# A change to a kernel

A Trainium2 kernel in raw Bass for eight cores. Each change is traced through the code before it is run; then its result is given, and at the end why.

## The inputs

From the reference program:

~~~python
kernel_name = 'mk_sandwich_d1_jaxref_1024_ee7b4f'
~~~

The reference program's inputs, by name, type and shape, before any split over the cores:

~~~text
L0_attn_x: float32 [8, 2048, 1024]
L0_attn_wq: float32 [1024, 1024]
L0_attn_wk: float32 [1024, 1024]
L0_attn_wv: float32 [1024, 1024]
L0_attn_wgq: float32 [1024, 512]
L0_attn_wgk: float32 [1024, 512]
L0_attn_wgv: float32 [1024, 512]
L0_attn_r_out_w: float32 [512, 1024]
L0_attn_gate_local_w: float32 [16, 64]
L0_attn_gate_remote_w: float32 [16, 64]
L0_attn_w_out: float32 [1024, 1024]
L0_ffn_packed_weight: int32 [262144]
L0_ffn_weight_scale: float32 [1]
L0_ffn_bias: float32 [1024]
~~~

## The kernel

This version passes the check below. Parts that the changes do not touch are left out, as marked.

~~~python
import contextlib
import numpy as np
import concourse.bass as bass
import concourse.mybir as mybir
from concourse.bass_utils import run_bass_kernel_spmd
from concourse.alu_op_type import AluOpType as OP
F32 = mybir.dt.float32
BF16 = mybir.dt.bfloat16
I32 = mybir.dt.int32
AF = mybir.ActivationFunctionType
AX = mybir.AxisListType.X
S = 2048
D = 1024
# ... lines 14 to 18 left out
NUNIT = 24
def projection(i):
    return i if i < 8 else i + 4
class Count:
    def __init__(self, sem):
        self.sem = sem
# ... lines 25 to 29 left out
def build_program():
# ... lines 31 to 41 left out
    wout_h = hbm_in("wout", [128, 8, 1024])
# ... lines 43 to 61 left out
    sb = lambda name, shape, dt=F32: es.enter_context(nc.sbuf_tensor(name, shape, dt))
    sem = lambda name: es.enter_context(nc.semaphore(name))
    def generation(*tensors):
        with contextlib.ExitStack() as g:
            return [g.enter_context(nc.sbuf_tensor(*t)) for t in tensors]
# ... lines 67 to 70 left out
    with es:
        ident = sb("identt", [128, 128])
        wg_s = sb("wgs", [128, 8, 32])
        pooled = sb("pooled", [128, 8, 64])
        gkbd = sb("gkbd", [128, 4, 128])
        gvbd = sb("gvbd", [128, 4, 128])
        stage = [sb(f"stage{i}", [128, 512]) for i in range(4)]
        gtmp = sb("gtmp", [128, 32])
        gr_tm = sb("grtm", [128, 16])
        sm = sb("small", [128, 128])
        col = lambda i, n=1: sm[:, i:i + n]
# ... lines 82 to 109 left out
        w_raw, w_sum = (wr0, wr1), (wt0, wt1)
# ... lines 111 to 130 left out
        x_ring, h_tm, vB12 = (xr0, xr1, xr2, xr3), (ht0, ht1), v_sum[3]
        lpT, lp, rst, grT = (lpT0, lpT1), (lp0, lp1), (rst0, rst1), (grT0, grT1)
        xs, mix, remg, z = (xs0, xs1), (mx0, mx1), (rm0, rm1), (z0, z1)
        (U1, U2, U3), (bias_bc, upper, lower, lmask) = region(
            "RU", 1536,
            [(f"U{i}", [128, 512], F32) for i in range(1, 4)],
            [("biasbc", [128, D], F32), ("uppers", [128, 128], I32), ("lowers", [128, 128], F32),
             ("lmasks", [128, 2, 64], F32)])
        ppS = es.enter_context(nc.psum_tensor("ppS", [128, 4, 512], F32))
        psum = [ppS[:, i] for i in range(4)]
        psum += [es.enter_context(nc.psum_tensor(f"pp{i}", [128, 512], F32))[:] for i in range(4, 8)]
# ... lines 142 to 148 left out
        ws_col, eps = col(126), col(127)
        low = col(88)
        unmagic = col(89)
        c_nb2 = 104
        d_id, d_small, d_gw = sem("d_id"), sem("d_small"), sem("d_gw")
        d_x = [sem(f"d_x{i}") for i in range(4)]
        d_wl = [sem(f"d_wl{i}") for i in range(2)]
        d_wr = [sem(f"d_wr{i}") for i in range(2)]
# ... lines 157 to 169 left out
        d_wo = sem("d_wo")
        p_hT, p_gp, p_gkv, p_m = sem("p_hT"), sem("p_gp"), sem("p_gkv"), sem("p_m")
        p_1, p_2, p_3, p_4, p_5, p_6, p_7 = [sem(f"p_{i}") for i in range(1, 8)]
# ... lines 173 to 175 left out
        a_ln, a_rs1, a_hT, a_gp = sem("a_ln"), sem("a_rs1"), sem("a_hT"), sem("a_gp")
        a_u1, a_u2, a_u3, a_c21 = sem("a_u1"), sem("a_u2"), sem("a_u3"), sem("a_c21")
        a_gkv, a_m, a_le, a_lpT, a_grT = (sem("a_gkv"), sem("a_m"), sem("a_le"), sem("a_lpT"),
                                          sem("a_grT"))
# ... lines 180 to 187 stand in the diff
        v_ls, v_lp, v_gr, v_rm = sem("v_ls"), sem("v_lp"), sem("v_gr"), sem("v_rm")
        v_nm, v_p2, v_r, v_mix = sem("v_nm"), sem("v_p2"), sem("v_r"), sem("v_mix")
# ... lines 190 to 200 left out
        def sync_program(E):
            def load_x(t):
                if t >= 4:
                    E.wait_ge(v_h, t - 3)
                E.dma_start(out=x_ring[t % 4][:], in_=x_h[128 * t:128 * (t + 1), :]
                            ).then_inc(d_x[t % 4], 16)
# ... lines 207 to 216 stand in the diff
                                "p c (k n) -> p c k n", n=128)
                            ).then_inc((d_wr if right else d_wl)[slot], 16)
            def load_vB(n, t):
                E.dma_start(out=t[:], in_=wv_h[n]).then_inc(d_vB[n], 16)
            load_x(0)
# ... lines 222 to 257 stand in the diff
            E.dma_start(out=wgv_s[:], in_=wgv_h).then_inc(d_wg, 16)
            E.wait_ge(p_gkv, 2)
            E.dma_start(out=wgqT_s[:], in_=wgqT_h).then_inc(d_wm, 16)
            E.dma_start(out=rout_s[:], in_=rout_h).then_inc(d_wm, 16)
            E.wait_ge(p_3, NUNIT)
            E.wait_ge(v_c11, NUNIT)
            E.wait_ge(v_c22, NUNIT)
            E.wait_ge(v_c12, NUNIT)
# ... lines 266 to 269 left out
            E.dma_start(out=bias_bc[:], in_=bass.AP(bias_h.tensor, 0, [[0, 128], [1, D]])
# ... lines 271 to 276 left out
            for i in range(4):
                E.wait_ge(d_st[i], 16 * (NUNIT + 2))
            for c in range(4):
# ... lines 280 to 288 stand in the diff
                E.dma_start(out=v_ring[T % 4][:], in_=v_d[T]).then_inc(d_v[T % 4], 16)
# ... lines 290 to 296 left out
            def store_rem(bk):
                for mp in range(4):
                    n = 4 * bk + mp
                    E.wait_ge(v_rm, n + 1)
                    E.dma_start(out=rem_d[2 * bk:2 * bk + 2, :, 256 * mp:256 * (mp + 1)
                                          ].rearrange("t p n -> p t n"),
                                in_=rst[n % 2][:]).then_inc(d_rs[n % 2], 16)
            def spread_gates(bk):
# ... lines 305 to 310 left out
                for hp in range(2):
                    E.dma_start(out=grb[bk % 2][64 * hp:64 * hp + 64],
                                in_=bass.AP(gr_d.tensor, 4096 * bk + 1024 * hp,
# ... lines 314 to 316 left out
            for bk in range(8):
                if 1 <= bk < 7:
                    store_rem(bk - 1)
# ... lines 320 to 325 stand in the diff
                        load_k(T)
# ... lines 327 to 374 left out
        def tensor_program(E):
            def transpose_h(t):
                E.wait_ge(v_h, t + 1)
                if t:
                    E.wait_ge(a_hT, 2 * t)
                for half in range(2):
                    for r in range(4):
                        c = 4 * half + r
                        i = E.matmul(psum[6 + half][:, 128 * r:128 * (r + 1)],
                                     h_tm[t % 2][:, 128 * c:128 * (c + 1)], ident[:],
                                     is_transpose=True, start=True, stop=True)
                    i.then_inc(p_hT, 1)
            def factors(u, p):
                P, r = divmod(u, 12)
                block = lambda tb, kh: hfm[:, 2 * P + tb, 4 * kh:4 * kh + 4]
# ... lines 390 to 397 left out
            def wait_weights(u, p):
# ... lines 399 to 408 left out
                if p in (1, 2):
                    E.wait_ge(d_wl[i % 2], 16 * (i // 2 + 1))
                elif p == 3:
                    E.wait_ge(d_wr[i % 2], 16 * (i // 2 + 1))
                else:
                    E.wait_ge(g_t, 4 * i + {5: 1, 6: 2, 7: 3, 4: 4}[p])
            def product(u, p, bank, start, done):
                wait_weights(u, p)
                a, b = factors(u, p)
                r = u % 12
                for k in range(4):
                    if r >= 8:
                        j = r - 8
                        i = E.matmul(bank, a[:, k, 128 * j:128 * (j + 1)], b[:, k],
                                     start=start and k == 0, stop=(k == 3),
                                     skip_group_check=True)
                    else:
                        i = E.matmul(bank, b[:, k], a[:, k], start=start and k == 0,
                                     stop=(k == 3), skip_group_check=True)
                i.then_inc(done, 1)
            def piece(u, p, bank, j, done):
# ... lines 430 to 433 left out
                                 stop=(j == 3 and k == 3), skip_group_check=True)
# ... lines 435 to 475 stand in the diff
                E.wait_ge(a_hT, 2 * j + 2)
                for n in range(2):
                    if j == 0:
                        E.wait_ge(d_wl[n], 16)
                    piece(n, 1, bank_x(n), j, p_1)
                    if n == 0 and j < 3:
                        transpose_h(j + 1)
                    piece(n, 2, bank_z(n), j, p_2)
            for t in range(4, 8):
                transpose_h(t)
            def latents():
                E.wait_ge(d_wg, 32)
                E.wait_ge(v_pool, 16)
                E.wait_ge(a_hT, 32)
                for bank, w in ((6, wgk_s), (7, wgv_s)):
                    for c in range(4):
                        for k in range(8):
                            i = E.matmul(psum[bank][:, 64 * c:64 * c + 64],
# ... lines 494 to 496 left out
            def fold():
                E.wait_ge(d_wm, 32)
                E.wait_ge(a_gkv, 4)
                for ib in range(8):
# ... lines 501 to 507 stand in the diff
            def folded_values(c):
# ... lines 509 to 523 stand in the diff
            E.wait_ge(v_c11, NUNIT)
            fold()
            def latent_scores(t):
# ... lines 527 to 530 left out
                for k in range(8):
                    h = hfm[:, t // 4, k, 128 * (t % 4):128 * (t % 4) + 128]
# ... lines 533 to 542 stand in the diff
                bk = t // 2
# ... lines 544 to 546 left out
                for c, rows in enumerate(chunks(bk)):
                    i = E.matmul(psum[5][0:rows, 128 * c:128 * (c + 1)],
# ... lines 549 to 554 left out
                E.matmul(psum[3][0:16, 0:128], gr_tm[:], ident[:],
                         is_transpose=True, start=True, stop=True).then_inc(p_grT, 1)
            def remote(bk, mp):
                n = 4 * bk + mp
                if mp == 0:
                    E.wait_ge(a_lpT, 2 * bk + 2)
                if n >= 2:
                    E.wait_ge(v_rm, n - 1)
                bank = psum[6 + n % 2]
                rows = chunks(bk)
                for ml in range(2):
                    out = bank[:].rearrange("p (t m n) -> p t m n", t=2, m=2)[:, :, ml]
                    for c, r in enumerate(rows):
                        m = 2 * mp + ml
                        i = E.matmul(out, Gp[0:r, c, 128 * m:128 * (m + 1)], lpT[bk % 2][0:r, c],
                                     start=(c == 0), stop=(c == len(rows) - 1))
                i.then_inc(p_r, 1)
            E.wait_ge(a_m, 8)
# ... lines 573 to 587 stand in the diff
                t, q = divmod(d, ND)
                if d:
                    E.wait_ge(a_exp, 4 * d)
                else:
                    E.wait_ge(a_gp, 8)
# ... lines 593 to 606 left out
            def transpose_p(d, pair):
# ... lines 608 to 613 left out
                for hi in range(2):
                    for s in range(0 if t else 1, 2):
                        i = E.matmul(psum[4][:, 256 * hi + 128 * s:256 * hi + 128 * (s + 1)],
# ... lines 617 to 619 left out
            def values(d):
# ... lines 621 to 628 left out
                elif d % 2 == 0:
                    E.wait_ge(v_mix, d // 2)
                for pair in range(2):
# ... lines 632 to 634 left out
                    for term in range(max(0, 1 - t), 3 if t >= 2 else 2):
                        for hi in range(2):
# ... lines 637 to 639 left out
                            i = E.matmul(psum[5][64 * hi:64 * hi + 64,
# ... lines 641 to 646 left out
            def out_proj(w, half, *ks):
                for k in ks:
                    if k == 0:
                        E.wait_ge(v_mix, 2 * w + 1)
# ... lines 651 to 657 stand in the diff
                    wo = (wo_b if k >= 4 else wo_a)[:, k % 4, 512 * half:512 * (half + 1)]
                    i = E.matmul(psum[6], mix[w % 2][:, k], wo, start=(k == 0), stop=(k == 7))
                    if k == 7:
                        i.then_inc(p_w, 1)
            def transpose_k(e, half):
# ... lines 663 to 668 left out
                for r in range(4):
                    c = 4 * half + r
                    i = E.matmul(psum[7][:, 128 * r:128 * (r + 1)], u[:, 128 * c:128 * (c + 1)],
                                 ident[:], is_transpose=True, start=True, stop=True)
                i.then_inc(p_kT, 1)
            def ffn(f, half):
# ... lines 675 to 679 left out
                for ic in range(8):
                    i = E.matmul(psum[7], kT[:, ic], tern[:, ic, 512 * half:512 * (half + 1)],
# ... lines 682 to 712 left out
        def vector_program(E):
            step = Count(v_step)
            def chained(instr):
                E.wait_ge(v_step, step.inc(instr))
# ... lines 717 to 721 left out
            E.memset(eps, 1.0e-5).then_inc(v_eps, 1)
# ... lines 723 to 725 left out
            E.memset(gvbd[:], 0.0).then_inc(v_zero, 1)
            def statistics(t):
                xr = x_ring[t % 4]
                E.wait_ge(d_x[t % 4], 16 * (t // 4 + 1))
                if t:
                    E.wait_ge(v_var1, t)
                bn(0, xr, 0)
                bn(0, xr, 1).then_inc(v_st1, 1)
            def variance(t):
# ... lines 735 to 737 left out
                aggregate(0).then_inc(v_var1, 1)
            def normalise(t):
                E.wait_ge(a_rs1, t + 1)
                chained(E.scalar_tensor_tensor(col(c_nb), col(c_mv), -1.0, col(c_rs), OP.mult,
                                               OP.mult))
                if t >= 2:
                    E.wait_ge(p_hT, 2 * (t - 1))
                E.tensor_scalar(h_tm[t % 2][:], x_ring[t % 4][:], col(c_rs), col(c_nb), OP.mult,
                                OP.add).then_inc(v_h, 1)
            def ln1(t):
                statistics(t)
                variance(t)
                normalise(t)
            def pool(t):
                E.wait_ge(a_hT, 2 * t + 2)
                j = t % 4
# ... lines 754 to 780 stand in the diff
                    E.wait_ge(a_hT, 2 * (8 * P + 4 + j) + 2)
                    if P:
                        E.wait_ge(p_7 if n == 3 else p_5, 12)
                    a21 = hfm[:, 2 * P + 1, 0:4, cols]
                    if n == 1:
                        E.tensor_tensor(h_sum[0][:, :, cols], a21, hfm[:, 2 * P + 1, 4:8, cols], OP.add
                                        ).then_inc(v_s1, 1)
                    else:
                        E.tensor_tensor(h_sum[2][:, :, cols], hfm[:, 2 * P, 0:4, cols], a21, OP.subtract
                                        ).then_inc(v_s3, 1)
            def scale(u):
                return 0.125 if u % 12 < 4 else 1.0
            def block_11(u):
                E.wait_ge(p_2, u + 1)
                E.wait_ge(a_u1, u + 1)
                if u:
                    E.wait_ge(d_st[0], 16 * u)
                E.scalar_tensor_tensor(stage[0][:], psum[3 if u == 1 else 4], scale(u), U1[:],
                                       OP.mult, OP.add).then_inc(v_c11, 1)
            def block_22(u):
                E.wait_ge(p_5, u + 1)
                E.wait_ge(a_u3, u + 1)
                if u:
                    E.wait_ge(d_st[2], 16 * u)
                E.scalar_tensor_tensor(stage[2][:], psum[2 + u % 2], scale(u), U3[:],
                                       OP.mult, OP.add).then_inc(v_c22, 1)
            def block_12(u):
                E.wait_ge(p_3, u + 1)
                E.wait_ge(a_u2, u + 1)
                if u:
                    E.wait_ge(d_st[3], 16 * u)
                E.scalar_tensor_tensor(stage[3][:], psum[2 + u % 2], scale(u), U2[:],
                                       OP.mult, OP.add).then_inc(v_c12, 1)
            statistics(0)
            for t in range(8):
                variance(t)
# ... lines 817 to 845 stand in the diff
            def unpack(n):
# ... lines 847 to 852 left out
            E.wait_ge(p_3, NUNIT)
            E.tensor_copy(MW[:, :, 0:32], wg_s[:]).then_inc(v_wgc, 1)
            E.wait_ge(d_small, 80)
            chained(E.tensor_scalar(ws_col, ws_col, 1.0 / 127.0, None, OP.mult))
            def latent_shift(t):
                bk, b = t // 2, t % 2
                o, w = off(bk), width(bk)
# ... lines 860 to 866 stand in the diff
                chained(E.reduce_max(col(c_mx, 8), every.rearrange("p (n h) -> p h n", h=8), axis=AX))
                if t >= 2:
                    E.wait_ge(p_lpT, t - 1)
                E.tensor_tensor(lp[b][:, 0:w].rearrange("p (n h) -> p n h", h=8),
                                every.rearrange("p (n h) -> p n h", h=8),
                                bass.AP(sm, c_mx, [[128, 128], [0, w // 8], [1, 8]]),
                                OP.subtract).then_inc(v_ls, 1)
            def latent_norm(t):
# ... lines 875 to 877 left out
                chained(E.tensor_scalar(gtmp[:], gtmp[:], 1.0, None, OP.add))
                E.reciprocal(gl_s[:, t], gtmp[:, 16:32])
                if t:
                    E.wait_ge(p_grT, t)
                E.reciprocal(gr_tm[:], gtmp[:, 0:16]).then_inc(v_gr, 1)
                probs = lp[b][:, 0:w]
                chained(E.reduce_sum(col(c_sum, 8), probs.rearrange("p (n h) -> p h n", h=8), axis=AX))
                chained(E.reciprocal(col(c_sum, 8), col(c_sum, 8)))
                view = probs.rearrange("p (n h) -> p n h", h=8)
                E.tensor_tensor(view, view, bass.AP(sm, c_sum, [[128, 128], [0, w // 8], [1, 8]]),
                                OP.mult).then_inc(v_lp, 1)
            def gate_remote(bk, mp):
                n = 4 * bk + mp
                E.wait_ge(p_r, n + 1)
                if mp == 0:
                    E.wait_ge(d_grb[bk % 2], 32 * (bk // 2 + 1))
                if n >= 2:
                    E.wait_ge(d_rs[n % 2], 16 * (n // 2))
                E.tensor_tensor(rst[n % 2][:],
                                psum[6 + n % 2].rearrange("p (t n) -> p t n", t=2),
                                grb[bk % 2][:, :, 256 * mp:256 * (mp + 1)], OP.mult
                                ).then_inc(v_rm, 1)
            for t in range(NT):
                latent_shift(t)
                latent_norm(t)
                if t < 4:
# ... lines 904 to 910 stand in the diff
                t = d // ND
                heads = ppS[:, 2 * pair:2 * pair + 2]
                every = bass.AP(upper, 0, [[128, 128], [0, 2], [1, 128]])
                oldest = heads[:, :, 0:128] if t >= 2 else bass.AP(sm, 88, [[128, 128], [0, 2],
                                                                            [0, 128]])
                E.wait_ge(p_sc, 4 * d + 2 * pair + 2)
                chained(E.copy_predicated(heads[:, :, 256:384], every, oldest))
                E.reduce_max(col(c_nm + 4 * (d % 2) + 2 * pair, 2),
                             heads[:, :, 128 if t else 256:384], axis=AX, negate=True
                             ).then_inc(v_nm, 1)
            def factor(d):
# ... lines 922 to 926 left out
                chained(E.reciprocal(col(c, 4), col(c_l + 4 * (d % 2), 4)))
                E.tensor_tensor(col(c, 4), col(c, 4), gl_s[:, t, 4 * q:4 * q + 4], OP.mult
                                ).then_inc(v_r, 1)
            def newest(d, pair):
                E.wait_ge(a_pt, 2 * d + pair + 1)
                E.wait_ge(p_pv, d)
                E.tensor_tensor(P2[pair][:], PT[pair][:, :, 1],
                                bass.AP(lower, 0, [[128, 128], [0, 2], [1, 128]]), OP.mult
# ... lines 935 to 945 left out
            def residual(e):
# ... lines 947 to 952 left out
                E.scalar_tensor_tensor(y1[e % 3][:], ao[e % 2][:], col(c_rs + 1), xs[e % 2][:],
                                       OP.mult, OP.add).then_inc(v_y1, 1)
# ... lines 955 to 959 left out
            def quantize(e):
# ... lines 961 to 966 left out
                E.tensor_scalar(u[:], u[:], col(c_s), MAGIC, OP.mult, OP.add).then_inc(v_k, 1)
                E.tensor_scalar(col(c_fsc + e % 2), col(c_d), ws_col, None, OP.mult)
            def ffn_out(f, half):
# ... lines 970 to 973 left out
                E.scalar_tensor_tensor(z[f % 2][:, hs], psum[7], col(c_fsc + f % 2),
                                       bias_bc[:, hs], OP.mult, OP.add).then_inc(v_z, 1)
            for d in range(ND * (NT + 4)):
# ... lines 977 to 1015 left out
                if q == 3 and second:
                    E.wait_ge(v_z, 2 * f + 2)
                    bn(3, z[f % 2], 0)
                    chained(bn(3, z[f % 2], 1))
# ... lines 1020 to 1025 left out
                if t == 0:
                    gate_remote(6 + q // 2, 2 * (q % 2))
                    gate_remote(6 + q // 2, 2 * (q % 2) + 1)
        def scalar_program(E):
            lns = Count(a_ln)
            def rsqrt(c, done):
                E.wait_ge(a_ln, lns.inc(E.activation(col(c_rs + c), col(c_mv + 2 * c + 1), AF.Ln,
                                                     bias=eps)))
                E.activation(col(c_rs + c), col(c_rs + c), AF.Exp, scale=-0.5).then_inc(done, 1)
            def rs1(t):
                E.wait_ge(v_var1, t + 1)
                if t:
                    E.wait_ge(v_h, t)
                rsqrt(0, a_rs1)
            def hT_out(t):
                for half in range(2):
                    E.wait_ge(p_hT, 2 * t + half + 1)
                    E.copy(hfm[:, t // 4, 4 * half:4 * half + 4, 128 * (t % 4):128 * (t % 4) + 128],
                           psum[6 + half][:].rearrange("p (k n) -> p k n", n=128)
                           ).then_inc(a_hT, 1)
            def scale(u):
                return 0.125 if u % 12 < 4 else 1.0
            def partial(u, out, done, taken, freed):
# ... lines 1049 to 1060 stand in the diff
                E.wait_ge(done, u + 1)
                if r >= 8:
                    out = v_d[8 * P + 4 * rows + r - 8, :, 512 * half:512 * (half + 1)]
                    src = stage[n][:]
                else:
                    tb = 2 * P + rows
                    out = (k_d if r >= 4 else q_d)[4 * tb:4 * tb + 4, :, 4 * half + r % 4
# ... lines 1068 to 1106 stand in the diff
                    E.wait_ge(p_gkv, j + 1)
                    for hp in range(2):
                        rows = slice(64 * hp, 64 * hp + 64)
# ... lines 1110 to 1132 stand in the diff
            store(NUNIT - 1, 3, v_c12)
            fold_out()
            def latent_exp(t):
                w = width(t // 2)
                E.wait_ge(v_ls, t + 1)
                E.activation(gtmp[:], gtmp[:], AF.Exp, scale=-1.0).then_inc(a_le, 1)
                E.activation(lp[t % 2][:, 0:w], lp[t % 2][:, 0:w], AF.Exp, scale=0.125
                             ).then_inc(a_le, 1)
            def latents_T_out(t):
# ... lines 1142 to 1148 left out
                if full:
                    i = E.copy(dst[:, 0:full, 128 * b:128 * b + 128],
                               psum[5][:, 0:128 * full].rearrange("p (c n) -> p c n", n=128))
                if full < len(rows):
                    i = E.copy(dst[0:64, full, 128 * b:128 * b + 128],
                               psum[5][0:64, 128 * full:128 * full + 128])
                i.then_inc(a_lpT, 1)
                E.wait_ge(p_grT, t + 1)
                if bk >= 2:
                    E.wait_ge(d_gr[bk % 2], 16 * (bk // 2))
# ... lines 1159 to 1166 stand in the diff
            def exps(d, pair):
                n = 256 if d >= ND else 128
                for hi in range(2):
# ... lines 1170 to 1173 left out
                    E.activation(Pb[d % 2][:, j, 256 - n:256], ppS[:, j, 384 - n:384],
                                 AF.Exp, bias=col(c_nm + 4 * (d % 2) + j),
                                 accum_out=col(c_l + 4 * (d % 2) + j)).then_inc(a_exp, 1)
            def p_out(d, pair):
# ... lines 1178 to 1180 left out
                src = psum[4].rearrange("p (h s n) -> p h s n", s=2, n=128)
                if d >= ND:
                    E.copy(PT[pair][:], src).then_inc(a_pt, 1)
                else:
                    E.copy(PT[pair][:, :, 1], src[:, :, 1]).then_inc(a_pt, 1)
            def attn_out(w, half):
# ... lines 1187 to 1189 left out
                E.copy(ao[w % 2][:, 512 * half:512 * (half + 1)], psum[6]).then_inc(a_ao, 1)
            def kT_out(e, half):
# ... lines 1192 to 1194 left out
                E.activation(kT[:, 4 * half:4 * half + 4],
                             psum[7].rearrange("p (c n) -> p c n", n=128), AF.Identity,
                             bias=unmagic).then_inc(a_kT, 1)
            for d in range(ND * (NT + 4)):
# ... lines 1199 to 1221 left out
                if q == 1 and third:
# ... lines 1223 to 1225 left out
                    E.activation(yo[g % 2][:], z[g % 2][:], AF.Identity, scale=col(c_rs + 3),
                                 bias=col(c_nb + 3)).then_inc(a_n4, 1)
# ... lines 1228 to 1234 left out
        def gpsimd_program(E):
            def weight_sums(i):
                slot = i % 2
                b11, b21, b12, b22 = [w_raw[slot][:, c] for c in range(4)]
                t1, t2, t3, t4 = [w_sum[slot][:, c] for c in range(4)]
                E.wait_ge(d_wl[slot], 16 * (i // 2 + 1))
                E.wait_ge(d_wr[slot], 16 * (i // 2 + 1))
                if i >= 2:
                    E.wait_ge(p_3, projection(i - 2) + 1)
# ... lines 1244 to 1248 left out
                E.tensor_tensor(t4, b21, t2, OP.subtract).then_inc(g_t, 1)
            def value_weight_sums():
# ... lines 1251 to 1256 stand in the diff
                E.wait_ge(g_tv, 1)
                E.tensor_tensor(t2, vB22[:], t1, OP.subtract).then_inc(g_tv, 1)
                E.tensor_tensor(t3, vB22[:], vB12[:], OP.subtract).then_inc(g_tv, 1)
                E.wait_ge(g_tv, 3)
                E.tensor_tensor(t4, vB21[:], t2, OP.subtract).then_inc(g_tv, 1)
            def sums(P):
                for j in range(4):
                    cols = slice(128 * j, 128 * (j + 1))
                    E.wait_ge(v_s1, 4 * P + j + 1)
                    if P:
                        E.wait_ge(p_6, 12)
                    E.tensor_tensor(h_sum[1][:, :, cols], h_sum[0][:, :, cols], hfm[:, 2 * P, 0:4, cols],
                                    OP.subtract).then_inc(g_s2, 1)
                for j in range(4):
                    cols = slice(128 * j, 128 * (j + 1))
                    E.wait_ge(g_s2, 4 * P + j + 1)
                    if P:
                        E.wait_ge(p_3, 12)
                    E.tensor_tensor(h_sum[3][:, :, cols], hfm[:, 2 * P, 4:8, cols], h_sum[1][:, :, cols],
                                    OP.subtract).then_inc(g_s4, 1)
            def unpack(n):
# ... lines 1278 to 1280 left out
                if n == 0:
                    E.wait_ge(p_3, NUNIT)
# ... lines 1283 to 1291 stand in the diff
            weight_sums(8)
            weight_sums(9)
            sums(1)
# ... lines 1295 to 1298 left out
            for d in range(ND * (NT + 4)):
                t, q = divmod(d, ND)
                n = 256 if t else 128
                if d < NSLOT:
                    E.wait_ge(v_r, d + 1)
                    for j in range(4):
                        i = E.tensor_scalar(Pb[d % 2][:, j, 256 - n:256], Pb[d % 2][:, j, 256 - n:256],
                                            col(c_r + 4 * (d % 2) + j), None, OP.mult)
# ... lines 1307 to 1382 left out
~~~

## The check

Each version is built for the chip and then run in the instruction-level simulator with its race detector on. The run must end, and the outputs must be finite and agree with the reference within bounds. A version can fail by a data race, a semaphore race, a deadlock, NaN or inf, wrong values, a read of memory that it has not written, or a refusal by the build. The simulator fills memory that was never written with NaN and refuses most reads of bytes that still belong to an earlier tile.

## Change 1, to the kernel above

~~~diff
--- before.py
+++ after.py
@@ -180,8 +180,8 @@
         a_exp, a_pt, a_ao, a_rs2 = sem("a_exp"), sem("a_pt"), sem("a_ao"), sem("a_rs2")
         a_rs3, a_kT, a_rs4, a_n4 = sem("a_rs3"), sem("a_kT"), sem("a_rs4"), sem("a_n4")
         v_st1 = sem("v_st1")
-        v_step, v_var1, v_h, v_pool, v_wg = (sem("v_step"), sem("v_var1"), sem("v_h"),
-                                             sem("v_pool"), sem("v_wg"))
+        v_step, v_var1, v_h, v_pool = sem("v_step"), sem("v_var1"), sem("v_h"), sem("v_pool")
+        v_gl, v_gr2 = sem("v_gl"), sem("v_gr2")
         v_eps, v_zero, v_wgc = sem("v_eps"), sem("v_zero"), sem("v_wgc")
         v_c11, v_c22, v_c12, v_s1, v_s3 = (sem("v_c11"), sem("v_c22"), sem("v_c12"), sem("v_s1"),
                                            sem("v_s3"))
@@ -207,10 +207,10 @@
             def load_w(i, right):
                 m, slot = i % 4, i % 2
                 if i >= 2:
-                    E.wait_ge(p_3, projection(i - 2) + 1)
+                    E.wait_ge(p_3 if right else p_2, projection(i - 2) + 1)
                     E.wait_ge(g_t, 4 * (i - 2) + 4)
                     if i < 6:
-                        E.wait_ge(v_wg, i - 1)
+                        E.wait_ge(v_gr2 if right else v_gl, i - 1)
                 E.dma_start(out=w_raw[slot][:, 2 * right:2 * right + 2],
                             in_=(wk_h if i // 4 % 2 else wq_h)[m][:, 2 * right:2 * right + 2
                                                                    ].rearrange(
@@ -222,36 +222,42 @@
             E.dma_start(out=ident[:], in_=ident_h).then_inc(d_id, 16)
             load_w(0, 0)
             load_x(1)
+            load_x(2)
             load_w(1, 0)
-            load_x(2)
             load_x(3)
+            load_x(4)
+            load_x(5)
             load_w(0, 1)
-            for t in range(4, 8):
-                load_x(t)
-            load_w(1, 1)
+            load_x(6)
+            load_x(7)
             E.dma_start(out=gwl_s[:], in_=bass.AP(gwl_h.tensor, 0, [[0, 128], [1, D]])
                         ).then_inc(d_gw, 16)
             E.dma_start(out=gwr_s[:], in_=bass.AP(gwr_h.tensor, 0, [[0, 128], [1, D]])
                         ).then_inc(d_gw, 16)
+            load_w(1, 1)
             E.dma_start(out=ws_col, in_=bass.AP(ws_h.tensor, 0, [[0, 128], [1, 1]])
                         ).then_inc(d_small, 16)
             for t in range(8, 12):
                 load_x(t)
+            load_w(2, 0)
             load_vB(1, vB21)
             load_vB(3, vB22)
-            for i in range(2, 8):
+            load_w(3, 0)
+            load_w(2, 1)
+            load_w(4, 0)
+            load_x(12)
+            load_w(3, 1)
+            load_x(13)
+            load_w(5, 0)
+            load_x(14)
+            load_w(4, 1)
+            load_x(15)
+            load_vB(0, vB11)
+            load_vB(2, vB12)
+            for i in range(6, 16):
                 load_w(i, 0)
-                load_w(i, 1)
-                if i < 4:
-                    load_x(8 + 2 * i)
-                    load_x(9 + 2 * i)
-                if i == 5:
-                    E.wait_ge(v_wg, 4)
-                    load_vB(0, vB11)
-                    load_vB(2, vB12)
-            for i in range(8, 16):
-                load_w(i, 0)
-                load_w(i, 1)
+                load_w(i - 1, 1)
+            load_w(15, 1)
             E.wait_ge(p_3, projection(15) + 1)
             E.wait_ge(g_t, 64)
             E.dma_start(out=wgk_s[:], in_=wgk_h).then_inc(d_wg, 16)
@@ -280,9 +286,11 @@
                 E.dma_start(out=Gp[:, c], in_=bass.AP(g_d.tensor, 16 * 1024 * c,
                                                       [[1024, 16], [65536, 8], [1, 1024]])
                             ).then_inc(d_gp, 16)
-            E.wait_ge(p_m, 8)
-            E.dma_start(out=wo_a[:], in_=wout_h[:, 0:4]).then_inc(d_wo, 16)
-            E.dma_start(out=wo_b[:], in_=wout_h[:, 4:8]).then_inc(d_wo, 16)
+            def load_wout(k):
+                if k == 0:
+                    E.wait_ge(p_m, 8)
+                E.dma_start(out=(wo_b if k >= 4 else wo_a)[:, k % 4], in_=wout_h[:, k]
+                            ).then_inc(d_wo, 16)
             def load_k(T):
                 E.dma_start(out=k_ring[T % 4][:], in_=k_d[T]).then_inc(d_k[T % 4], 16)
             def load_v(T):
@@ -320,6 +328,9 @@
                 spread_gates(bk)
                 if bk in (1, 3, 5):
                     load_pk((bk + 1) // 2)
+                if 2 <= bk < 6:
+                    load_wout(2 * bk - 4)
+                    load_wout(2 * bk - 3)
                 if bk == 1:
                     E.wait_ge(p_lsc, 4)
                     for T in range(3):
@@ -435,41 +446,54 @@
                 if j == 3:
                     i.then_inc(done, 1)
             def bank_x(u):
-                return psum[u % 2]
+                return psum[(0, 1, 5)[u % 3]]
             def bank_y(u):
                 return psum[2 + u % 2]
             def bank_z(u):
                 return psum[3 if u == 1 else 4]
+            def product_1(u):
+                if u >= 3:
+                    E.wait_ge(a_c21, u - 2)
+                product(u, 1, bank_x(u), True, p_1)
+            def product_2(u):
+                E.wait_ge(v_c11, u)
+                product(u, 2, bank_z(u), True, p_2)
+            def product_3(u):
+                E.wait_ge(v_c22, u + 1)
+                product(u, 3, bank_y(u), False, p_3)
             def product_4(u):
                 E.wait_ge(a_u3, u + 1)
                 product(u, 4, bank_x(u), False, p_4)
-            def product_3(u):
-                E.wait_ge(v_c22, u + 1)
-                product(u, 3, bank_y(u), False, p_3)
-            def unit(u):
-                if u >= 2:
-                    E.wait_ge(a_c21, u - 1)
-                    product(u, 1, bank_x(u), True, p_1)
-                if u:
-                    product_4(u - 1)
+            def product_5(u):
                 if u >= 2:
                     E.wait_ge(v_c12, u - 1)
                 elif u == 1:
                     E.wait_ge(v_c11, 2)
                 product(u, 5, bank_y(u), True, p_5)
-                if u:
-                    product_3(u - 1)
+            def product_6(u):
                 E.wait_ge(a_u1, u + 1)
                 product(u, 6, bank_x(u), False, p_6)
+            def product_7(u):
+                E.wait_ge(a_u2, u + 1)
+                product(u, 7, bank_x(u), False, p_7)
+            def step(u):
+                if u != 1:
+                    product_5(u)
+                if u:
+                    product_4(u - 1)
+                    product_3(u - 1)
+                if 3 <= u < 7:
+                    transpose_h(2 * u + 3)
+                product_6(u)
+                if u == 0:
+                    product_5(1)
+                elif u < NUNIT - 1:
+                    product_2(u + 1)
+                product_7(u)
+                if u < NUNIT - 2:
+                    product_1(u + 2)
                 if 2 <= u < 6:
                     transpose_h(2 * u + 4)
-                if u >= 2:
-                    E.wait_ge(v_c11, u)
-                    product(u, 2, bank_z(u), True, p_2)
-                E.wait_ge(a_u2, u + 1)
-                product(u, 7, bank_x(u), False, p_7)
-                if 2 <= u < 6:
-                    transpose_h(2 * u + 5)
             E.wait_ge(d_id, 16)
             transpose_h(0)
             for j in range(4):
@@ -501,7 +525,7 @@
                     if ib >= 2:
                         E.wait_ge(a_m, ib - 1)
                     for c in range(4):
-                        i = E.matmul(psum[4 + ib % 2][:, 128 * c:128 * (c + 1)],
+                        i = E.matmul(psum[6 + ib % 2][:, 128 * c:128 * (c + 1)],
                                      wgqT_s[:, c, 128 * ib:128 * (ib + 1)], gkbd[:, c],
                                      start=True, stop=True)
                     i.then_inc(p_m, 1)
@@ -509,15 +533,14 @@
                 for half in range(2):
                     n = 2 * c + half
                     if n == 0:
-                        E.wait_ge(a_c21, NUNIT)
-                        E.wait_ge(v_c12, NUNIT)
-                    if n >= 3:
-                        E.wait_ge(a_gp, n - 2)
-                    E.matmul(psum[n % 3], gvbd[:, c], rout_s[:, c, 512 * half:512 * (half + 1)],
+                        E.wait_ge(a_gkv, 4)
+                    if n >= 2:
+                        E.wait_ge(a_gp, n - 1)
+                    E.matmul(psum[6 + n % 2], gvbd[:, c], rout_s[:, c, 512 * half:512 * (half + 1)],
                              start=True, stop=True).then_inc(p_gp, 1)
             for n in range(NUNIT):
-                unit(n)
-                if n == 22:
+                step(n)
+                if n == 21:
                     latents()
             product_4(NUNIT - 1)
             product_3(NUNIT - 1)
@@ -533,10 +556,10 @@
                     i = E.matmul(psum[4][:, 0:n], h, MW[:, k, 32 - off(bk):32 - off(bk) + n],
                                  start=(k == 0), stop=(k == 7))
                 if bk == 7:
-                    E.wait_ge(a_gp, 8)
+                    E.wait_ge(v_c12, NUNIT)
                     for k in range(8):
                         h = hfm[:, t // 4, k, 128 * (t % 4):128 * (t % 4) + 128]
-                        i = E.matmul(psum[t - 14][:, 0:32], h, MW[:, k, 0:32],
+                        i = E.matmul(psum[t - 12][:, 0:32], h, MW[:, k, 0:32],
                                      start=(k == 0), stop=(k == 7))
                 i.then_inc(p_lsc, 1)
             def transpose_latents(t):
@@ -573,15 +596,21 @@
             E.wait_ge(v_wgc, 1)
             for t in range(NT):
                 latent_scores(t)
-                if t < 4:
-                    folded_values(t)
-                if t == 4:
+                if t < 2:
+                    folded_values(2 * t)
+                    folded_values(2 * t + 1)
+                if t == 5:
                     E.wait_ge(d_gp, 64)
-                if t >= 4:
+                    remote(0, 0)
+                    remote(0, 1)
+                if t >= 6:
                     remote((t - 4) // 2, 2 * (t % 2))
                 if t:
                     transpose_latents(t - 1)
-                if t >= 4:
+                if t == 5:
+                    remote(0, 2)
+                    remote(0, 3)
+                if t >= 6:
                     remote((t - 4) // 2, 2 * (t % 2) + 1)
             transpose_latents(NT - 1)
             def scores(d):
@@ -651,7 +680,7 @@
                         if w or half:
                             E.wait_ge(a_ao, 2 * w + half)
                         else:
-                            E.wait_ge(d_wo, 32)
+                            E.wait_ge(d_wo, 128)
                             E.wait_ge(v_rm, 32)
                     if k == 4:
                         E.wait_ge(v_mix, 2 * w + 2)
@@ -754,27 +783,26 @@
                 E.reduce_sum(pooled[:, :, 4 * t:4 * t + 4],
                              hfm[:, t // 4, :, 128 * j:128 * (j + 1)].rearrange(
                                  "p k (s q) -> p k s q", q=32), axis=AX).then_inc(v_pool, 1)
-            def gate_weights(m):
-                E.wait_ge(d_wl[m % 2], 16 * (m // 2 + 1))
-                E.wait_ge(d_wr[m % 2], 16 * (m // 2 + 1))
-                E.wait_ge(*((v_wg, m) if m else (d_gw, 32)))
-                for right in range(2):
-                    block = w_raw[m % 2][:, 2 * right:2 * right + 2].rearrange(
-                        "p a k n -> p (a k) n")
-                    p = 4 * right + m
-                    for side, gw in ((0, gwr_s), (1, gwl_s)):
-                        gview = bass.AP(gw, 128 * p, [[D, 128], [0, 8], [1, 128]])
-                        chained(E.tensor_tensor(prod[:], block, gview, OP.mult))
-                        heads = prod[:].rearrange("p k (h d) -> p k h d", d=64)
-                        if side == 0:
-                            i = E.reduce_sum(bass.AP(wg_s, p, [[256, 128], [32, 8], [8, 2]]), heads,
-                                             axis=AX)
-                        else:
-                            i = E.reduce_sum(wg_s[:, :, 16 + 2 * p:18 + 2 * p], heads, axis=AX)
-                        if side and right:
-                            i.then_inc(v_wg, 1)
-                        else:
-                            chained(i)
+            def gate_weights(m, right):
+                E.wait_ge((d_wr if right else d_wl)[m % 2], 16 * (m // 2 + 1))
+                if m == 0 and right == 0:
+                    E.wait_ge(d_gw, 32)
+                elif right:
+                    E.wait_ge(v_gl, m + 1)
+                else:
+                    E.wait_ge(v_gr2, m)
+                block = w_raw[m % 2][:, 2 * right:2 * right + 2].rearrange("p a k n -> p (a k) n")
+                p = 4 * right + m
+                for side, gw in ((0, gwr_s), (1, gwl_s)):
+                    gview = bass.AP(gw, 128 * p, [[D, 128], [0, 8], [1, 128]])
+                    chained(E.tensor_tensor(prod[:], block, gview, OP.mult))
+                    heads = prod[:].rearrange("p k (h d) -> p k h d", d=64)
+                    if side == 0:
+                        chained(E.reduce_sum(bass.AP(wg_s, p, [[256, 128], [32, 8], [8, 2]]), heads,
+                                             axis=AX))
+                    else:
+                        E.reduce_sum(wg_s[:, :, 16 + 2 * p:18 + 2 * p], heads, axis=AX
+                                     ).then_inc(v_gr2 if right else v_gl, 1)
             def sums(P, n):
                 for j in range(4):
                     cols = slice(128 * j, 128 * (j + 1))
@@ -817,29 +845,43 @@
                 if t < 7:
                     statistics(t + 1)
                 normalise(t)
-                if t in (4, 5):
-                    block_11(t - 4)
             sums(0, 1)
+            block_11(0)
             sums(0, 3)
+            block_11(1)
             for n in range(NUNIT):
                 if n < 2:
-                    for t in range(4 * n, 4 * n + 4):
-                        pool(t)
+                    pool(4 * n)
+                    pool(4 * n + 1)
                 if 2 <= n < 6:
-                    for t in (2 * n + 4, 2 * n + 5):
-                        ln1(t)
+                    ln1(2 * n + 4)
                 if n < 4:
-                    gate_weights(n)
-                if 3 <= n < 7:
-                    pool(2 * n + 2)
-                    pool(2 * n + 3)
+                    gate_weights(n, 0)
+                elif n == 4:
+                    pool(8)
+                    pool(9)
+                elif n == 5:
+                    pool(11)
                 if n:
                     block_12(n - 1)
                 if n == 11:
                     sums(1, 1)
-                if n >= 2:
-                    block_11(n)
+                if n < 4:
+                    gate_weights(n, 1)
+                elif n < 6:
+                    ln1(2 * n + 5)
+                    pool(2 * n + 2)
+                if 0 < n < NUNIT - 1:
+                    block_11(n + 1)
                 block_22(n)
+                if n < 2:
+                    pool(4 * n + 2)
+                    pool(4 * n + 3)
+                elif n < 4:
+                    ln1(2 * n + 5)
+                elif n == 6:
+                    for t in range(13, 16):
+                        pool(t)
                 if n == 11:
                     sums(1, 3)
             block_12(NUNIT - 1)
@@ -860,7 +902,7 @@
                 E.wait_ge(p_lsc, t + 1)
                 if t:
                     E.wait_ge(a_le, 2 * t)
-                E.tensor_copy(gtmp[:], psum[4 if bk < 7 else t - 14][:, 0:32])
+                E.tensor_copy(gtmp[:], psum[4 if bk < 7 else t - 12][:, 0:32])
                 seen = psum[4][:, o + w - 64:o + w]
                 chained(E.tensor_tensor(seen, seen, lmask[:, b], OP.add))
                 every = psum[4][:, o:o + w]
@@ -904,7 +946,10 @@
                     unpack(t)
                 elif t >= 6:
                     unpack(t - 2)
-                if t >= 4:
+                if t == 5:
+                    for mp in range(4):
+                        gate_remote(0, mp)
+                if t >= 6:
                     gate_remote((t - 4) // 2, 2 * (t % 2))
                     gate_remote((t - 4) // 2, 2 * (t % 2) + 1)
             def shift(d, pair):
@@ -1049,12 +1094,14 @@
                 E.wait_ge(done, u + 1)
                 if u:
                     E.wait_ge(freed, u)
-                E.activation(out[:], psum[u % 2], AF.Copy, scale=scale(u)).then_inc(taken, 1)
+                E.activation(out[:], psum[(0, 1, 5)[u % 3]], AF.Copy, scale=scale(u)
+                             ).then_inc(taken, 1)
             def block_21(u):
                 E.wait_ge(p_4, u + 1)
                 if u:
                     E.wait_ge(d_st[1], 16 * u)
-                E.activation(stage[1][:], psum[u % 2], AF.Copy, scale=scale(u)).then_inc(a_c21, 1)
+                E.activation(stage[1][:], psum[(0, 1, 5)[u % 3]], AF.Copy, scale=scale(u)
+                             ).then_inc(a_c21, 1)
             def store(u, n, done):
                 P, r = divmod(u, 12)
                 rows, half = int(n in (1, 2)), int(n in (2, 3))
@@ -1068,39 +1115,6 @@
                                                    ].rearrange("t p n -> p t n")
                     src = stage[n][:].rearrange("p (t n) -> p t n", n=128)
                 E.dma_start(out=out, in_=src).then_inc(d_st[n], 16)
-            E.wait_ge(v_eps, 1)
-            E.activation(col(90), eps, AF.Ln)
-            rs1(0)
-            for t in range(8):
-                if t < 4:
-                    rs1(t + 1)
-                hT_out(t)
-                if t in (3, 4):
-                    partial(t - 3, U1, p_1, a_u1, v_c11)
-                if t in (4, 5):
-                    store(t - 4, 0, v_c11)
-                if 3 <= t < 6:
-                    rs1(t + 2)
-            for n in range(NUNIT):
-                if 2 <= n < 6:
-                    rs1(2 * n + 4)
-                if n >= 2:
-                    partial(n, U1, p_1, a_u1, v_c11)
-                if 2 <= n < 6:
-                    rs1(2 * n + 5)
-                if n:
-                    block_21(n - 1)
-                    store(n - 1, 1, a_c21)
-                    store(n - 1, 2, v_c22)
-                    store(n - 1, 3, v_c12)
-                partial(n, U2, p_6, a_u2, v_c12)
-                if 2 <= n < 6:
-                    hT_out(2 * n + 4)
-                if n >= 2:
-                    store(n, 0, v_c11)
-                partial(n, U3, p_7, a_u3, v_c22)
-                if 2 <= n < 6:
-                    hT_out(2 * n + 5)
             def latents_out():
                 E.wait_ge(v_zero, 1)
                 for j, dst in ((0, gkbd), (1, gvbd)):
@@ -1110,23 +1124,59 @@
                         E.activation(dst[rows, :, 64 * hp:64 * hp + 64],
                                      psum[6 + j][rows, 0:256].rearrange("p (c n) -> p c n", n=64),
                                      AF.Copy, scale=1.0 / 32.0).then_inc(a_gkv, 1)
+            E.wait_ge(v_eps, 1)
+            E.activation(col(90), eps, AF.Ln)
+            rs1(0)
+            for t in range(8):
+                if t < 7:
+                    rs1(t + 1)
+                hT_out(t)
+                if t == 3:
+                    partial(0, U1, p_1, a_u1, v_c11)
+            store(0, 0, v_c11)
+            partial(1, U1, p_1, a_u1, v_c11)
+            store(1, 0, v_c11)
+            for n in range(NUNIT):
+                if 2 <= n < 6:
+                    rs1(2 * n + 4)
+                if n:
+                    block_21(n - 1)
+                    store(n - 1, 1, a_c21)
+                    store(n - 1, 2, v_c22)
+                if 3 <= n < 7:
+                    hT_out(2 * n + 3)
+                if n:
+                    store(n - 1, 3, v_c12)
+                partial(n, U2, p_6, a_u2, v_c12)
+                if 4 <= n < 6:
+                    rs1(2 * n + 5)
+                if 0 < n < NUNIT - 1:
+                    store(n + 1, 0, v_c11)
+                partial(n, U3, p_7, a_u3, v_c22)
+                if n < NUNIT - 2:
+                    partial(n + 2, U1, p_1, a_u1, v_c11)
+                if 2 <= n < 4:
+                    rs1(2 * n + 5)
+                if 2 <= n < 6:
+                    hT_out(2 * n + 4)
+                if n == 21:
+                    latents_out()
             def fold_out():
                 for ib in range(8):
                     E.wait_ge(p_m, ib + 1)
                     E.copy(MW[:, ib, 32:544].rearrange("p (n h) -> p h n", h=8),
-                           psum[4 + ib % 2][:].rearrange("p (h n) -> p h n", n=64)
+                           psum[6 + ib % 2][:].rearrange("p (h n) -> p h n", n=64)
                            ).then_inc(a_m, 1)
             def folded_values_out(c):
                 for half in range(2):
                     n = 2 * c + half
                     E.wait_ge(p_gp, n + 1)
                     E.wait_ge(d_st[n % 4], 16 * (NUNIT + n // 4))
-                    E.copy(stage[n % 4][:], psum[n % 3]).then_inc(a_gp, 1)
+                    E.copy(stage[n % 4][:], psum[6 + n % 2]).then_inc(a_gp, 1)
                     E.wait_ge(a_gp, n + 1)
                     E.dma_start(out=g_d[2 * c:2 * c + 2, :, 512 * half:512 * (half + 1)
                                         ].rearrange("h n o -> (h n) o"), in_=stage[n % 4][:]
                                 ).then_inc(d_st[n % 4], 16)
-            latents_out()
             block_21(NUNIT - 1)
             store(NUNIT - 1, 1, a_c21)
             store(NUNIT - 1, 2, v_c22)
@@ -1159,8 +1209,9 @@
                 E.copy(grT[bk % 2][:, b], psum[3][0:16, 0:128]).then_inc(a_grT, 1)
             for t in range(NT):
                 latent_exp(t)
-                if t < 4:
-                    folded_values_out(t)
+                if t < 2:
+                    folded_values_out(2 * t)
+                    folded_values_out(2 * t + 1)
                 if t:
                     latents_T_out(t - 1)
             latents_T_out(NT - 1)
@@ -1251,6 +1302,7 @@
                 t1, t2, t3, t4 = [t[:] for t in v_sum]
                 E.wait_ge(v_h, NT)
                 E.wait_ge(p_hT, 2 * NT)
+                E.wait_ge(v_gr2, 4)
                 for n in range(4):
                     E.wait_ge(d_vB[n], 16)
                 E.tensor_tensor(t1, vB12[:], vB11[:], OP.subtract).then_inc(g_tv, 1)
@@ -1283,9 +1335,10 @@
                 E.tensor_copy(out, pk_t[:]).then_inc(g_pk, 1)
                 E.wait_ge(g_pk, n + 1)
                 E.tensor_scalar(out, out, 1.0, None, OP.subtract).then_inc(g_tern, 1)
+            E.wait_ge(v_h, 7)
             weight_sums(0)
+            sums(0)
             weight_sums(1)
-            sums(0)
             for i in range(2, 8):
                 weight_sums(i)
             value_weight_sums()
~~~

### Trace

1. Hunks in order.
- `v_wg` is replaced by `v_gl` and `v_gr2`.
- `load_w` waits `p_2` or `p_3` per half, and the sync load order changes.
- `load_wout` splits `wo_a`/`wo_b` into eight loads on `d_wo`; `out_proj` waits 128.
- `bank_x` becomes banks 0, 1, 5; `step` reorders products, and `latents` moves to n = 21.
- `fold` and `folded_values` move to banks 6 and 7.
- `latent_scores` for bk 7 writes `psum[t - 12]` and waits `v_c12`.
- `remote(0, *)` and `gate_remote(0, *)` move to t = 5.
- `gate_weights` splits per half; vector order of `pool`, `ln1`, `block_11` changes.
- `latent_shift` reads `psum[t - 12]`.
- Scalar reads rotated banks and changes order; gpsimd waits `v_gr2` and `v_h`.

2. Can the load order lock sync? `load_x(7)` waits `v_h` 4; `normalise(3)` needs `p_hT` 4, `transpose_h(1)`, which of the weight loads needs only `d_wl[0]`, already queued. `load_w(2, 0)` waits `p_2` 1, `g_t` 4, `v_gl` 1; `weight_sums(0)` needs `load_w(0, 1)`, earlier. `load_w(3, 1)` waits `p_3` 2, in `step(2)`, whose products 2 and 1 use `load_w(3, 0)` and `load_w(4, 0)`, both earlier. `load_w(5, 0)` needs `g_t` 16, from `load_w(3, 1)`, earlier. In the loop, `load_w(8, 0)` needs `g_t` 28, so `load_w(6, 1)`, issued at i = 7. The last, `load_w(15, 1)`, follows the loop. No cycle.

3. Is a left half overwritten early? `wait_weights` uses `d_wl` for products 1 and 2 only; product 2 of a unit follows product 1. `p_2`, `g_t` and, below i = 6, `v_gl` cover the readers of the left half. `vB11` and `vB12` lost `v_wg` 4, but `load_x(15)` before them waits `v_h` 12, set after `gate_weights(3, 1)` on the vector queue, which the Trainium skill's TensorE page calls strict FIFO. Covered as far as printed.

4. Rotated banks. Units 0, 1, 2, 3 use 0, 1, 5, 0. `product_1(3)` in `step(1)` waits `a_c21` 1, set when `block_21(0)` has read bank 0. `product_1(23)`, in `step(21)`, waits `a_c21` 21, the read of unit 20, the same bank 5. `product_5(1)` writes bank 3, which `block_11(1)` reads; `v_c11` 2 orders them. `product_2(2)` writes bank 4 after `v_c11` 2. These banks are safe.

5. Scalar and vector order at n = 4. Vector: `ln1(12)`, `pool(8)`, `pool(9)`, `block_12(3)`, `ln1(13)`, `pool(10)`, `block_11(5)`, `block_22(4)`. Scalar: `rs1(12)`, `block_21(3)`, `hT_out(11)`, store waiting `v_c12` 4, `partial(4, U2)`, `rs1(13)`, store waiting `v_c11` 6. `normalise(13)` needs `p_hT` 24, from `transpose_h(11)` before `product_6(4)`. It runs through. At n = 6 `pool(15)` needs `a_hT` 32, from `hT_out(15)` early in scalar's n = 6. `pool` covers 0 to 15 once each.

6. End of units. `step(22)` runs `product_2(23)` and no `product_1`. `latents` after `step(21)` needs `d_wg` 32; sync loads it after `p_3` 20, in `step(20)`. `fold` writes banks 6 and 7 after `a_gkv` 4. `folded_values(0)` follows `E.wait_ge(a_m, 8)`, so the fold is drained; n >= 2 waits `a_gp` n - 1, the copy of n - 2. Settled.

7. `remote(0, 0)` at t = 5 waits `d_gp` 64, behind the stores of all eight folded halves, so banks 6 and 7 are drained. `remote(0, 2)` waits `v_rm` 1; vector reaches `gate_remote(0, 0)` after `latent_norm(5)`, which waits `p_grT` 5, from `transpose_latents(4)` just before it. No cycle. `load_wout` covers k 0 to 7 over bk 2 to 5, 8 × 16 = 128, matching the wait.

8. bk 7 of `latent_scores`. For t = 14 the target is `psum[2][:, 0:32]`, for t = 15 `psum[3][:, 0:32]`; formerly banks 0 and 1. The new wait `v_c12` 24 covers the unit readers of both. Who else uses bank 3 now? `transpose_latents` has `E.matmul(psum[3][0:16, 0:128], gr_tm[:], ident[:], is_transpose=True, ...)`, and scalar reads it by `E.copy(grT[bk % 2][:, b], psum[3][0:16, 0:128])`. Both run for every t.

9. Question: is the write of t = 15 ordered after scalar's read for t = 13? Tensor at t = 14 issues `transpose_latents(13)`, `remote(5, 1)`, then `latent_scores(15)`. Scalar does `latent_exp(14)`, then `latents_T_out(13)`, ending with the copy from bank 3 and `a_grT`. The printed wait of the new write is `v_c12`, plus what reuse of bank 4 needs in the omitted lines; vector's `latent_shift(14)`, before the exponential, frees bank 4. `remote(5, 1)` has n = 21 and waits `v_rm` 20, from `gate_remote(4, 3)` at vector t = 13. None names `a_grT` 14. A TensorE write and a ScalarE read can then meet in quadrant 0 of bank 3; the Trainium skill's PSUM page makes that a collision even at disjoint columns.

10. Question: does the t = 15 result survive until it is read? Tensor at t = 15 issues `latent_scores(15)`, `remote(5, 2)`, `transpose_latents(14)`, `remote(5, 3)`. The transpose writes partitions 0 to 15, columns 0 to 127 of bank 3, over the scores' columns 0 to 31. Its inputs come from `latent_norm(14)`, which vector runs before `latent_shift(15)`. `latent_shift(15)` copies `psum[3][:, 0:32]` after `p_lsc` 16 and `a_le` 30. `remote(5, 2)` is n = 22 and needs `v_rm` 21, from `gate_remote(5, 0)` at vector t = 14, also before that copy. So neither producer of the transpose's inputs nor the remote wait puts the transpose behind `latent_shift(15)`. The waits of lines 544 to 546 and 549 to 554 are not printed; no wait on this read was needed there while the scores lay in banks 0 and 1. Losing the race would also give wrong gates in sixteen rows.

11. Weighing: sync order, rotation, fold, folded values and gate weights close. Bank 3 is shared at t = 15 by the scores and by the gate transpose, with at least two unordered pairs on printed lines: scalar's read of t = 13 against the scores, and vector's read of the scores against the transpose of t = 14. The race detector should report this before values are compared; wrong values are the second guess. The remaining doubt is an unprinted wait in those functions.

Verdict before the run: it fails with a data race (chance of passing: 9 in 100).

### Result

The version failed with a data race.

~~~text
PsumBankConflict: PSUM bank conflict (core 0): PE WRITE(ppS) and the earlier Activation READ(ppS) both use PSUM bank 3, partitions 0-31, and nothing orders them: the earlier instruction is Activation instruction #349 and engine PE is only synchronized with Activation instructions through #344.
Prior Instruction I-9225 : ACT TensorCopy out=[dt.float32@grT0_set+128:[[256, 16], [1, 128]]] in=[dt.float32@ppS_set+1536:[[2048, 16], [1, 128]]]  update:S[a_grT]++1
Current Instruction I-1843 :  PE Matmult out=[dt.float32@ppS_set+1536:[[2048, 128], [1, 32]]] in=[dt.float32@MW_set:[[4352, 128], [1, 32]], dt.float32@hfm_set+12672:[[16384, 128], [1, 128]]] start_tensor_calc=True stop_tensor_calc=False tile_size=(128, 128) tile_position=(0, 0) 
~~~

## Trying a fix

Step 9 found it: Activation #349 is scalar's bank 3 copy for t = 13 (`grT0_set+128`), the PE write is t = 15's gate scores (`hfm_set+12672`), synchronised only through #344. Step 10's pair shares the bank. Bank 2 for both tiles cures both, since no gate transpose writes there.

~~~diff
--- before.py
+++ after.py
@@ -560,5 +560,5 @@
                     for k in range(8):
                         h = hfm[:, t // 4, k, 128 * (t % 4):128 * (t % 4) + 128]
-                        i = E.matmul(psum[t - 12][:, 0:32], h, MW[:, k, 0:32],
+                        i = E.matmul(psum[2][:, 0:32], h, MW[:, k, 0:32],
                                      start=(k == 0), stop=(k == 7))
                 i.then_inc(p_lsc, 1)
@@ -903,5 +903,5 @@
                 if t:
                     E.wait_ge(a_le, 2 * t)
-                E.tensor_copy(gtmp[:], psum[4 if bk < 7 else t - 12][:, 0:32])
+                E.tensor_copy(gtmp[:], psum[4 if bk < 7 else 2][:, 0:32])
                 seen = psum[4][:, o + w - 64:o + w]
                 chained(E.tensor_tensor(seen, seen, lmask[:, b], OP.add))
~~~

The write for t = 15 now follows `latent_shift(14)`'s read of bank 2, because reuse of bank 4 already has to wait for later reads in that same function. `v_c12` 24 covers the unit readers, and `transpose_latents(15)` likely holds the attention scores back until `latent_shift(15)` is done. The new risk is that tiles 14 and 15 share a bank. A hidden fault in the later attention part or in the `wout` loads weighs more. Chance of passing: 83 in 100.

The patched version passed the check.

The run confirms the cause in the simulator; the patched version was not run on a chip. The patch cures the fault: the gate scores of t = 15 leave bank 3 and join those of t = 14, which lay in bank 2 already, and `v_c12` stays the unit wait. It gives up a separate bank for t = 15, whose scores must now follow the read for t = 14. The forecast guessed at left-out lines for that order and for the attention scores; the pass agrees. No hunk was tested alone.

## Why change 1 failed

The rule that decides the case is in the message: a TensorE write and a ScalarE read use one bank and quadrant and nothing orders them; by the Trainium skill's PSUM page the two collide when they overlap in time, disjoint columns included. Before the change the bk 7 gate scores lay in banks 0 and 1, where no gate transpose or its drain comes, so no wait on that drain was needed. The change put the scores of t = 15 in bank 3 and added only the `v_c12` wait, which does not cover scalar's copy for t = 13. Here the columns overlap as well: the write covers columns 0 to 31 and the copy reads columns 0 to 127 of partitions 0 to 15, so an early write could also replace gates that were not yet copied. On a chip that collision would follow whenever the two overlap in time; this was not run on one.

The trace in hindsight. Step 9 decided it. Steps 9 and 10 leaned on left-out waits in `latent_scores` and `transpose_latents`, and the message settles step 9's doubt. Step 10's second pair, the transpose of t = 14 over unread t = 15 scores, was not reported. The run stopped at the first pair, and the left-out lines of `transpose_latents` leave the second unproved; the patched version lacks it because its scores lie in bank 2, which the gate transpose does not write. The pass also supports the closings of steps 2 to 7 in the simulator, since all those lines remain.

To carry over. When a change moves a result to another PSUM bank, list every present user of the new bank over the same span, including small transposes and their drains on ScalarE, and find what orders the new write after each earlier access by another engine. Then find what orders each later write to that bank after the read of the moved result.
